# Rescheduling of the pipelined attention and FFN kernel: expert down-projections moved into the early phases through the work bank, the end of chunk-0 attention spread over phase G, and a shorter MLP phase

A Trainium2 kernel in raw Bass, reviewed for correctness before it was run.

## The reference

~~~python
import numpy as np
import jax
import jax.numpy as jnp
def _softmax(x, axis=-1):
    return jax.nn.softmax(x, axis=axis)
def _gelu(x):
    return jax.nn.gelu(x, approximate=True)
def _silu(x):
    return jax.nn.silu(x)
def _sigmoid(x):
    return jax.nn.sigmoid(x)
def _layernorm(x, axis=-1, eps=1e-05):
    m = jnp.mean(x, axis=axis, keepdims=True)
    v = jnp.var(x, axis=axis, keepdims=True)
    return (x - m) / jnp.sqrt(v + eps)
def _scatter_add(tgt, idx, src, axis=0):
    return tgt.at[idx].add(src)
def _segment_sum(src, seg, n):
    return jax.ops.segment_sum(src, seg, n)
kernel_name = 'mk_prb_d1_jaxref_r8_21286a'
def setup_inputs(seed: int=0):
    np.random.seed(seed)
    _w = jnp.asarray
    def _L0_attn_setup():
        import jax, jax.numpy as jnp
        import numpy as np
        import math
        N_HEAD = 16
        N_EMBD = 128
        HEAD_DIM = N_EMBD // N_HEAD
        ROPE_BASE = 10000.0
        def _rope_cos_sin(T, dh, dtype):
            inv_freq = 1.0 / ROPE_BASE ** (jnp.arange(0, dh, 2, dtype=jnp.float32) / dh)
            freqs = jnp.arange(T, dtype=jnp.float32)[:, None] * inv_freq[None, :]
            cos = jnp.repeat(jnp.cos(freqs), 2, axis=-1).astype(dtype)
            sin = jnp.repeat(jnp.sin(freqs), 2, axis=-1).astype(dtype)
            return (cos, sin)
        def _apply_rope(x, cos, sin):
            x_even = x[..., ::2]
            x_odd = x[..., 1::2]
            x_rot = jnp.stack((-x_odd, x_even), axis=-1).reshape(x.shape)
            return x * cos + x_rot * sin
        key = jax.random.key(seed)
        k1, k2, k3 = jax.random.split(key, 3)
        B, T, C = (2, 256, N_EMBD)
        x = jax.random.normal(k1, (B, T, C), dtype=jnp.float32)
        Wqkv = jax.random.normal(k2, (C, 3 * C), dtype=jnp.float32) * (1.0 / math.sqrt(C))
        Wproj = jax.random.normal(k3, (C, C), dtype=jnp.float32) * (1.0 / math.sqrt(C))
        return {'x': x, 'Wqkv': Wqkv, 'Wproj': Wproj}
    _L0_attn_in = _L0_attn_setup()
    def _L0_ffn_setup():
        import jax, jax.numpy as jnp
        import numpy as np
        B, T, D = (2, 256, 128)
        DCD = 512
        RET = 128
        NEXP = 512
        NKEYS = 64
        H = 4
        KPH = 8
        key = jax.random.key(seed)
        ks = jax.random.split(key, 10)
        s = lambda k, shape, scale: jax.random.normal(k, shape, jnp.float32) * scale
        return {'hidden_states': jax.random.normal(ks[0], (B, T, D), jnp.float32), 'Wg': s(ks[1], (D, DCD), 0.02), 'bg': jnp.zeros((DCD,), jnp.float32), 'Wu': s(ks[2], (D, DCD), 0.02), 'bu': jnp.zeros((DCD,), jnp.float32), 'Wd': s(ks[3], (DCD, D), 0.02), 'bd': jnp.zeros((D,), jnp.float32), 'Wq': s(ks[4], (D, RET * H), 0.02), 'keys': s(ks[5], (H, NKEYS, 2, RET // 2), 0.02), 'down_embed': s(ks[6], (NEXP, D), 0.02), 'up_embed': s(ks[7], (NEXP, D), 0.02)}
    _L0_ffn_in = _L0_ffn_setup()
    _d = {'L0_attn_x': _L0_attn_in['x'], 'L0_attn_Wqkv': _L0_attn_in['Wqkv'], 'L0_attn_Wproj': _L0_attn_in['Wproj'], 'L0_ffn_Wg': _L0_ffn_in['Wg'], 'L0_ffn_bg': _L0_ffn_in['bg'], 'L0_ffn_Wu': _L0_ffn_in['Wu'], 'L0_ffn_bu': _L0_ffn_in['bu'], 'L0_ffn_Wd': _L0_ffn_in['Wd'], 'L0_ffn_bd': _L0_ffn_in['bd'], 'L0_ffn_Wq': _L0_ffn_in['Wq'], 'L0_ffn_keys': _L0_ffn_in['keys'], 'L0_ffn_down_embed': _L0_ffn_in['down_embed'], 'L0_ffn_up_embed': _L0_ffn_in['up_embed']}
    _x0 = _d['L0_attn_x']
    _d['L0_attn_x'] = jax.random.normal(jax.random.fold_in(jax.random.key(seed), 1), (4, 1024, 128), dtype=_x0.dtype)
    del _x0
    return _d
def reference(L0_attn_x, L0_attn_Wqkv, L0_attn_Wproj, L0_ffn_Wg, L0_ffn_bg, L0_ffn_Wu, L0_ffn_bu, L0_ffn_Wd, L0_ffn_bd, L0_ffn_Wq, L0_ffn_keys, L0_ffn_down_embed, L0_ffn_up_embed):
    def _L0_attn_ref(x, Wqkv, Wproj):
        import jax, jax.numpy as jnp
        import numpy as np
        import math
        N_HEAD = 16
        N_EMBD = 128
        HEAD_DIM = N_EMBD // N_HEAD
        ROPE_BASE = 10000.0
        def _rope_cos_sin(T, dh, dtype):
            inv_freq = 1.0 / ROPE_BASE ** (jnp.arange(0, dh, 2, dtype=jnp.float32) / dh)
            freqs = jnp.arange(T, dtype=jnp.float32)[:, None] * inv_freq[None, :]
            cos = jnp.repeat(jnp.cos(freqs), 2, axis=-1).astype(dtype)
            sin = jnp.repeat(jnp.sin(freqs), 2, axis=-1).astype(dtype)
            return (cos, sin)
        def _apply_rope(x, cos, sin):
            x_even = x[..., ::2]
            x_odd = x[..., 1::2]
            x_rot = jnp.stack((-x_odd, x_even), axis=-1).reshape(x.shape)
            return x * cos + x_rot * sin
        B, T, C = x.shape
        H, Dh = (N_HEAD, HEAD_DIM)
        qkv = x @ Wqkv
        q, k, v = jnp.split(qkv, 3, axis=-1)
        Q = q.reshape(B, T, H, Dh).transpose(0, 2, 1, 3)
        K = k.reshape(B, T, H, Dh).transpose(0, 2, 1, 3)
        V = v.reshape(B, T, H, Dh).transpose(0, 2, 1, 3)
        cos, sin = _rope_cos_sin(T, Dh, x.dtype)
        Q = _apply_rope(Q, cos, sin)
        K = _apply_rope(K, cos, sin)
        scores = jnp.einsum('bhqd,bhkd->bhqk', Q, K) / math.sqrt(Dh)
        causal = jnp.tril(jnp.ones((T, T), dtype=bool))
        scores = jnp.where(causal, scores, jnp.finfo(scores.dtype).min)
        attn = jax.nn.softmax(scores, axis=-1)
        y = jnp.einsum('bhqk,bhkd->bhqd', attn, V)
        y = y.transpose(0, 2, 1, 3).reshape(B, T, C)
        return y @ Wproj
    def _L0_ffn_ref(hidden_states, Wg, bg, Wu, bu, Wd, bd, Wq, keys, down_embed, up_embed):
        import jax, jax.numpy as jnp
        import numpy as np
        B, T, D = (2, 256, 128)
        DCD = 512
        RET = 128
        NEXP = 512
        NKEYS = 64
        H = 4
        KPH = 8
        b, t, d = hidden_states.shape
        q = (hidden_states @ Wq).reshape(b, t, 2, H, RET // 2)
        sim = jnp.einsum('btphn,hkpn->pbthk', q, keys)
        sc, ix = jax.lax.top_k(sim, KPH)
        sx, sy = (sc[0], sc[1])
        ixx, ixy = (ix[0], ix[1])
        all_sc = (sx[..., :, None] + sy[..., None, :]).reshape(b, t, H, KPH * KPH)
        all_ix = (ixx[..., :, None] * NKEYS + ixy[..., None, :]).reshape(b, t, H, KPH * KPH)
        scores, pk = jax.lax.top_k(all_sc, KPH)
        idx = jnp.take_along_axis(all_ix, pk, axis=-1)
        de = down_embed[idx]
        ue = up_embed[idx]
        w = jnp.einsum('btd,bthkd->bthk', hidden_states, de)
        w = jax.nn.silu(w) * jax.nn.softmax(scores, axis=-1)
        experts_states = jnp.einsum('bthk,bthkd->btd', w, ue)
        mlp = jax.nn.silu(hidden_states @ Wg + bg) * (hidden_states @ Wu + bu) @ Wd + bd
        return mlp + experts_states
    x = L0_attn_x
    xn = _layernorm(x, axis=-1)
    x = x + _L0_attn_ref(xn, L0_attn_Wqkv, L0_attn_Wproj) + _L0_ffn_ref(xn, L0_ffn_Wg, L0_ffn_bg, L0_ffn_Wu, L0_ffn_bu, L0_ffn_Wd, L0_ffn_bd, L0_ffn_Wq, L0_ffn_keys, L0_ffn_down_embed, L0_ffn_up_embed)
    return x
_drawn_inputs = setup_inputs
def setup_inputs(seed=0):
    import zlib
    import numpy as np
    out = dict(_drawn_inputs(seed))
    spreads = {'L0_ffn_bg': (0.0, 0.8), 'L0_ffn_bu': (0.0, 0.8), 'L0_ffn_bd': (0.0, 0.1)}
    factors = {'L0_ffn_Wg': 4.415,
     'L0_ffn_Wu': 4.352,
     'L0_ffn_Wd': 3.952,
     'L0_ffn_Wq': 8.0,
     'L0_ffn_keys': 8.0,
     'L0_ffn_down_embed': 7.042,
     'L0_ffn_up_embed': 7.631}
    for name, (base, spread) in spreads.items():
        noise = np.random.default_rng([zlib.crc32(name.encode()), seed]).standard_normal(out[name].shape)
        drawn = base * np.exp(spread * noise) if base else spread * noise
        out[name] = jnp.asarray(drawn.astype(out[name].dtype))
    for name, factor in factors.items():
        out[name] = (out[name] * factor).astype(out[name].dtype)
    return out
~~~

## The kernel before

This version passed the check below.

Parts that the change does not touch are left out, as marked.

~~~python
import numpy as np
import concourse.bass as bass
from concourse import mybir
from contextlib import ExitStack
F32 = mybir.dt.float32
BF16 = mybir.dt.bfloat16
ALU = mybir.AluOpType
ACT = mybir.ActivationFunctionType
AX = mybir.AxisListType
START = 1
B, T, D = 4, 1024, 128
H, DH = 16, 8
F = 512
NEXP, NKEYS, RH, KPH = 512, 64, 4, 8
HALF = D // 2
P = 128
NT = T // P
CHUNK = 512
NC = T // CHUNK
TPC = CHUNK // P
NF = F // P
PAIRS = H // 2
GROUPS = H // 4
XI = NEXP // NKEYS
TERMS = [(0, 0), (0, 1), (1, 0), (0, 2), (1, 1), (2, 0)]
KQ = len(TERMS) * DH
ROWS = P // 2
SCALE = float(DH) ** -0.5
MASKED = -1.0e30
EPS = 1e-5
NCAND = 20
def max_units(c):
    units = []
    for i in range(c * TPC, (c + 1) * TPC):
        for k0 in range(0, P * (i + 1), CHUNK):
            w = min(CHUNK, P * (i + 1) - k0)
            n = max(1, CHUNK // w)
            units += [(i, k0, w, list(range(h + e, h + 2 * n, 2))) for h in range(0, H, 2 * n) for e in range(2)]
    return units
def exp_units(c):
    n = 1 + c
    groups = [(g, kt) for g in range(GROUPS) for kt in range((c + 1) * TPC)]
    return [(c * PRODUCTS[0] + k, g, kt, list(range(4 * g + j, 4 * g + j + n)), max(0, kt - c * TPC) * P)
            for k, (g, kt) in enumerate(groups) for j in range(0, 4, n)]
PRODUCTS = [GROUPS * (c + 1) * TPC for c in range(NC)]
def next_tasks():
    tasks = [("xT", c) for c in range(NC)]
    for n in range(NT + 1):
        if n < NT:
            tasks.append(("qkv", n))
        if n >= 1:
            tasks.append(("parts", n - 1))
    return tasks + mlp_tasks()
def mlp_tasks():
    tasks = [(kind, c, f) for c in range(NC) for kind in ("down", "gate") for f in range(NF)]
    return tasks + [("up", c, f) for c in range(NC) for f in range(NF)]
NEXT = {t: k for k, t in enumerate(next_tasks())}
NNEXT = len(NEXT)
NMLP = len(mlp_tasks())
READER = {t: "scalar" if t[0] in ("down", "gate") else "vector" for t in NEXT}
NREAD = {e: sum(r == e for r in READER.values()) for e in ("scalar", "vector")}
RETRIEVAL = [("sim", 0), ("top", 1.5), ("cand", 2.5), ("best", 3.5), ("dif", 4.3), ("weights", 5),
             ("zsum", 6.2), ("zinv", 7), ("keep", 9), ("inside", 14), ("clip", 15)]
STAGES = [kind for kind, _ in RETRIEVAL]
def reads(t):
    return sum(READER[u] == READER[t] for u in NEXT if NEXT[u] <= NEXT[t])
EARLY = 14
PHASES = [("B", len(max_units(0)), 0.7), ("E", EARLY, 0.7), ("C", len(exp_units(0)), 1.2), ("G", 8, 1.0),
          ("D", len(exp_units(1)), 1.25), ("M", NMLP, 1.0)]
def build_slots():
    slots = {}
    line, now, begin = [], 0.0, {}
    for phase, steps, length in PHASES:
        begin[phase] = now
        for k in range(steps):
            line.append((now, phase, k))
            now += length
    total = now
    def put(phase, step, *tasks):
        slots.setdefault((phase, step), []).extend(tasks)
    def put_at(time, *tasks):
        time %= total
        _, phase, k = next((e for e in line if e[0] >= time), line[0])
        put(phase, k, *tasks)
    for n, (phase, start, slack) in enumerate(RETRIEVE_AT):
        for kind, after in RETRIEVAL:
            at = begin[phase] + start + (after if after < 8 else after + slack)
            if kind == "keep":
                for h in range(RH):
                    put_at(at + 1.2 * h, (kind, n, h))
            else:
                put_at(at, (kind, n))
    u = [len(exp_units(c)) for c in range(NC)]
    for e in range(NF):
        put_at(begin["C"] + EXPERTS_AT[0] + 2.4 * e, ("experts", 0, e))
        put_at(begin["D"] + EXPERTS_AT[1] + 2.5 * e, ("experts", 1, e))
        for c in range(NC):
            put("B", 1 + 18 * c + 3 * e, ("hidden", c, e))
    for g in range(GROUPS):
        at = (g + 1) * u[0] // GROUPS + 1
        put(*(("C", at) if at < u[0] else ("G", 0)), ("ycopy", 0, g))
        put(*(("C", at + 2) if at < u[0] else ("G", 1)), ("y", 0, g))
        at = (g + 1) * u[1] // GROUPS + 1
        put(*(("D", at) if at < u[1] else ("M", 0)), ("ycopy", 1, g))
        put(*(("D", at + 1) if at < u[1] else ("M", 1)), ("y", 1, g))
    put("G", 3, ("yT", 0))
    for e in range(NF + 1):
        put("D", 2 + e // 2, ("out", 0, e))
        put("M", 4 + e // 2, ("out", 1, e))
    put("D", 7, ("outT", 0))
    put("M", 3, ("yT", 1))
    put("M", 8, ("outT", 1))
    put("G", 0, ("ln",))
    put("G", 3, ("xn", 0), ("xT", 0))
    put("G", 5, ("xn", 1), ("xT", 1))
    for n in range(NT + 1):
        at = 3 + 48 * n // NT
        if n < NT:
            put("D", at, ("qkv", n))
        if n >= 1:
            put("D", at + 1, ("split", n - 1))
            put("D", at + 2, ("parts", n - 1))
    return slots
RETRIEVE_AT = [("M", 15, 0), ("B", 9, 0), ("B", 26, 0), ("C", 2, 0), ("C", 20, 0), ("C", 60, 0), ("D", 6, 4), ("D", 30, 4)]
EXPERTS_AT = (22, 60)
SLOTS = build_slots()
MAXIMA = {("B", k): [k] for k in range(len(max_units(0)))}
MAXIMA.update({("E", k): [len(MAXIMA) + k] for k in range(EARLY)})
_done = len(MAXIMA)
_left = len(max_units(0)) + len(max_units(1)) - _done
MAXIMA.update({("C", k): range(_done + _left * k // len(exp_units(0)), _done + _left * (k + 1) // len(exp_units(0)))
               for k in range(len(exp_units(0)))})
PREPARE = ("ln", "xn", "xT", "qkv", "split", "parts")
def is_next(phase, t):
    return t[0] in PREPARE or phase == "M" and t[0] in STAGES
class Pass:
    def __init__(self, i, j, base=0):
        self.i, self.j = i, j
        self.base = base
        order = []
        for phase, steps, _ in PHASES:
            if phase in "EG" and i is not None:
                order.append(("negmaxT", "EG".index(phase)))
            for k in range(steps):
                order += [t for t in self.side(phase, k) if t[0] in ("sim", "experts", "y", "yT", "outT")
                          or t[0] in ("hidden", "out") and t[2] == (NF - 1 if t[0] == "hidden" else NF)]
        self.work = {t: k for k, t in enumerate(order)}
        filling = [t for phase, steps, _ in PHASES for k in range(steps) for t in self.side(phase, k)
                   if t in self.work or t[0] in ("hidden", "out")]
        for before, t in zip(filling, filling[1:]):
            assert t[0] not in ("hidden", "out") or t[2] == 0 or before == (t[0], t[1], t[2] - 1)
    def side(self, phase, step):
        return [t for t in SLOTS.get((phase, step), [])
                if (self.j if is_next(phase, t) else self.i) is not None and not (self.i is None and phase != "M")]
    def batch(self, phase, t):
        return self.j if is_next(phase, t) else self.i
FIRST = Pass(None, 0)
NFIRST = len(FIRST.work)
NWORK = len(Pass(0, 1).work)
ALONE = [("ln",), ("xn", 0), ("xT", 0), ("xn", 1), ("xT", 1)]
for _n in range(NT + 1):
    if _n < NT:
        ALONE.append(("qkv", _n))
    if _n >= 1:
        ALONE += [("split", _n - 1), ("parts", _n - 1)]
def loop_pass(i):
    return Pass(i, i + 1, NFIRST + i * NWORK)
LAST = Pass(B - 1, None, NFIRST + (B - 1) * NWORK)
class Steps:
    def __init__(self, engine, sem, per_pass):
        self.engine, self.sem, self.per, self.base, self.n, self.first = engine, sem, per_pass, 0, 0, 0
    def begin(self, p):
# ... lines 173 to 175 left out
        self.n = 0
    def mark(self, ins):
        ins.then_inc(self.sem, 1)
        self.n += 1
        return self.n
    def need(self, n):
        self.engine.wait_ge(self.sem, START + self.base + n)
    def end(self, p):
        if p.i is not None:
            assert self.n == (self.per if p.j is not None else self.per - self.first), (self.n, self.per, self.first)
def build(nc, x, wqkv, wproj, wg, bg, wu, bu, wd, bd, wq, keys, down, up, rope, out):
    ctx = ExitStack()
    with ctx:
        def sb(name, shape, dt=F32):
            return ctx.enter_context(nc.sbuf_tensor(name, shape, dt))
        def sem(name):
            return ctx.enter_context(nc.semaphore(name))
        parts_dram = nc.dram_tensor("parts_scratch", (2, 3, P, T), BF16, kind="Internal").ap()
        negmax_dram = nc.dram_tensor("negmax_scratch", (2, 3, PAIRS, T), BF16, kind="Internal").ap()
# ... lines 195 to 214 left out
        NPT = 3
# ... lines 216 to 238 left out
        VW = (H - 1) * (DH + 1) + 32
# ... lines 240 to 261 left out
        ND = RH * (KPH + XI + NKEYS)
# ... lines 263 to 278 left out
        work = ctx.enter_context(nc.psum_tensor("work", [P, CHUNK], F32))
        mbank = ctx.enter_context(nc.psum_tensor("mbank", [P, 2, CHUNK], F32))
        sbank = ctx.enter_context(nc.psum_tensor("sbank", [P, 4, CHUNK], F32))
        ybank = ctx.enter_context(nc.psum_tensor("ybank", [P, CHUNK], F32))
        workb = work[:, :].bitcast(BF16)
        max_banks = [mbank[:, 0, :], mbank[:, 1, :], sbank[:, 2, :], sbank[:, 3, :]]
        NMB = len(max_banks)
# ... lines 286 to 332 left out
        NLOAD = 15
        NCONST = 11
        NSTACK = (len(TERMS) * 2 + 1) * 2
        NU = [len(exp_units(c)) for c in range(NC)]
        NM = [len(max_units(c)) for c in range(NC)]
        UNITS, MUNITS = sum(NU), sum(NM)
        PRODS = sum(PRODUCTS)
        SETUP = [downT[:, t * P:(t + 1) * P] for t in range(NF)]
        for h in range(RH):
            SETUP += [wqT[:, :], keysT[:, :], wsim[:, 0, h, :], wsim[:, 1, h, :]]
        def filled(e, p, t):
            e.wait_ge(work_filled, START + p.base + p.work[t] + 1)
        def copied(e, p, t):
            e.wait_ge(work_copied, START + p.base + p.work[t] + 1)
        def filled_before(e, p, t=None):
            e.wait_ge(work_filled, START + p.base + (p.work[t] + 1 if t else 0))
        def next_ready(e, b, t):
            e.wait_ge(next_filled, START + b * NNEXT + NEXT[t] + 1)
        def score_banks(k, heads):
            n = len(heads)
# ... lines 353 to 356 left out
        def _(sp):
# ... lines 358 to 370 left out
            ]:
                sp.dma_start(dst, src, allow_slow_non_contiguous=True).then_inc(weights_loaded, 16)
            for s in (x_loaded, res_loaded, parts_stored, parts_loaded, negmax_stored, negmax_loaded,
                      out_stored, xnT_moved, v_moved):
                sp.sem_inc(s, START)
            def load_rows(dst, batch, n0, n1, loaded):
                sp.dma_start(dst, batch[:, :, n0:n1, :].rearrange("b p n d -> (b p) n d")).then_inc(loaded, 16)
            def run(p, rows, next_rows, out_rows):
                i, j = p.i, p.j
# ... lines 380 to 382 left out
                if i is not None:
                    sp.wait_ge(work_copied, START + p.base)
                    load_rows(xres[:, :, :], rows, 0, TPC, res_loaded)
                    for c in range(NC):
                        cols = slice(c * CHUNK, (c + 1) * CHUNK)
                        copied(sp, p, ("negmaxT", c))
                        sp.dma_start(negmax_dram.rearrange("h s j t -> (h s j) t")[:, cols], negmaxT[:, :])\
                            .then_inc(negmax_stored, 16)
                        sp.wait_ge(negmax_stored, START + (i * NC + c + 1) * 16)
                        for hh in range(2):
                            r = HALF * hh + KQ
                            sp.dma_start(qs[r:r + 3, :, cols], negmax_dram[hh][:, :, cols])\
                                .then_inc(negmax_loaded, 16)
                    copied(sp, p, ("outT", 0))
                    sp.dma_start(out_rows[:, :, 0:TPC, :].rearrange("b p n d -> (b p) n d"), osb[:, :, :])\
                        .then_inc(out_stored, 16)
                    load_rows(xres[:, :, :], rows, TPC, NT, res_loaded)
                if j is not None:
                    sp.wait_ge(next_read_vector, START + j * NREAD["vector"] + reads(("parts", NT - 1)))
                    for s in range(3):
                        for a in range(2):
                            sp.dma_start(parts_dram[a, s], partsT[:, a, s, :]).then_inc(parts_stored, 16)
                    sp.wait_ge(scores_filled, START + j * UNITS)
                    sp.dma_start(xnT[:, :], xnT_next[:, :]).then_inc(xnT_moved, 16)
                    sp.wait_ge(parts_stored, START + (j + 1) * (6 * 16))
                    for t, pair in enumerate(TERMS):
                        for a, dst in ((0, qs), (1, ks)):
                            for hh in range(2):
                                src = parts_dram[a, pair[a]].rearrange("(j h d) t -> h d j t", h=2, d=DH)[hh]
                                r = HALF * hh + DH * t
                                sp.dma_start(dst[r:r + DH, :, :], src).then_inc(parts_loaded, 16)
                    for hh in range(2):
                        r = HALF * hh + KQ
# ... lines 416 to 425 left out
            run(LAST, x_v[B - 1:B], None, o_v[B - 1:B])
            sp.wait_ge(out_stored, START + B * NC * 16)
        @block.gpsimd
        def _(pool):
# ... lines 430 to 433 left out
            for m in (ident, identb):
                g.affine_select(out=m[:, :], in_=m[:, :], pattern=[[-1, P]], compare_op=ALU.not_equal, fill=1.0,
                                base=0, channel_multiplier=1).then_inc(consts_made, 1)
            g.affine_select(out=mask_qk[:, :], in_=mask_qk[:, :], pattern=[[-1, P]], compare_op=ALU.is_ge,
                            fill=MASKED, base=0, channel_multiplier=1).then_inc(consts_made, 1)
            g.affine_select(out=mask_kq[:, :], in_=mask_kq[:, :], pattern=[[1, P]], compare_op=ALU.is_ge,
                            fill=MASKED, base=0, channel_multiplier=-1).then_inc(consts_made, 1)
            g.memset(half_neg[:, :], -0.5).then_inc(consts_made, 1)
            g.memset(eps[:, :], EPS).then_inc(consts_made, 1)
# ... lines 443 to 504 left out
            def run(p):
                steps.begin(p)
                if p is FIRST:
                    for t in ALONE:
                        task(p, "D", t)
                for phase, count, _ in PHASES:
                    for k in range(count):
                        for t in p.side(phase, k):
                            task(p, phase, t)
                steps.end(p)
# ... lines 515 to 519 left out
        def _(act):
            a = nc.scalar
            for n, dst in enumerate(SETUP):
                act.wait_ge(setup_filled, n + 1)
                a.activation(dst, work[:, 0:dst.shape[-1]], ACT.Copy).then_inc(setup_copied, 1)
            act.wait_ge(weights_loaded, 16 * NLOAD)
            act.wait_ge(consts_made, NCONST)
            for s in (yT4_ready, edif_ready, probs_ready, next_read_scalar, work_copied):
                act.sem_inc(s, START)
            def task(p, phase, t):
                kind, b = t[0], p.batch(phase, t)
                if kind in ("negmaxT", "sim", "yT") or kind == "hidden" and t in p.work:
                    filled(act, p, t)
                if kind == "negmaxT":
                    act.wait_ge(negmax_stored, START + (b * NC + t[1]) * 16)
                    a.activation(negmaxT[:, :], workb[0:3 * H, 0:CHUNK], ACT.Copy).then_inc(work_copied, 1)
                elif kind == "sim":
                    n = t[1]
                    act.wait_ge(dif_ready, START + b * NT + n)
                    act.wait_ge(pairs_ready, START + (b * NT + n) * RH)
                    a.activation(sim[:, :, :], work[:, :].rearrange("p (g k) -> p g k", k=NKEYS), ACT.Copy)\
                        .then_inc(work_copied, 1)
                elif kind == "weights":
                    n = t[1]
                    act.wait_ge(dif_ready, START + b * NT + n + 1)
                    act.wait_ge(weighed, START + (b * NT + n) * RH)
                    a.activation(edif[:, :], dif[:, :], ACT.Exp).then_inc(edif_ready, 1)
                elif kind == "ycopy":
                    k = t[1] * GROUPS + t[2]
                    act.wait_ge(probs_used, START + b * PRODS + sum(PRODUCTS[:t[1]])
                                + (t[2] + 1) * PRODUCTS[t[1]] // GROUPS)
                    filled_before(act, p, ("y", (k - 1) // GROUPS, (k - 1) % GROUPS) if k else None)
                    a.activation(yT4[:, :], ybank[:, :], ACT.Copy).then_inc(yT4_ready, 1)
                elif kind == "yT":
                    a.activation(yT[:, :], work[:, :], ACT.Copy).then_inc(work_copied, 1)
                elif kind == "hidden" and t in p.work:
                    filled_before(act, p)
                    a.activation(hidden_sum[:, t[1], :], work[:, :], ACT.Identity, bias=bd_sb[:, 0:1])\
                        .then_inc(work_copied, 1)
            def silu(p, t):
                kind, c, f = t
                if p.i is not None:
                    filled_before(act, p, ("out", c, NF))
                next_ready(act, p.j, t)
                src = mbank[:, next_bank(t), :]
                if kind == "down":
                    a.activation(sexp[:, c, f, :], src, ACT.Silu).then_inc(next_read_scalar, 1)
                else:
                    a.activation(sgate[:, c, f, :], src, ACT.Silu, bias=bg_sb[:, f:f + 1])\
                        .then_inc(next_read_scalar, 1)
            def exponentials(p, c, n):
                prod, gr, kt, heads, q0 = exp_units(c)[n]
                k = sum(NU[:c]) + n
                act.wait_ge(scores_filled, START + p.i * UNITS + k + 1)
                act.wait_ge(probs_used, START + p.i * PRODS + max(prod + 1 - NPT, 0))
                j = heads[0] % 4
                a.activation(pT[:, prod % NPT, j:j + len(heads), q0:CHUNK], score_banks(k, heads)[:, :, q0:CHUNK],
                             ACT.Exp, scale=SCALE).then_inc(probs_ready, 1)
            def run(p):
                for phase, count, _ in PHASES:
                    for k in range(count):
                        if k == 0 and phase in "EG" and p.i is not None:
                            task(p, phase, ("negmaxT", "EG".index(phase)))
                        if phase in "CD" and p.i is not None:
                            exponentials(p, "CD".index(phase), k)
                        if phase == "M" and p.j is not None and READER[mlp_tasks()[k]] == "scalar":
                            silu(p, mlp_tasks()[k])
                        for t in p.side(phase, k):
                            task(p, phase, t)
            run(FIRST)
            with act.Fori(0, B - 1) as i:
                run(loop_pass(i))
            run(LAST)
        @block.vector
        def _(dve):
            v = nc.vector
            TOP_STEPS = 1 + 2 * RH + 4 + 2 + RH + 2
            steps = Steps(dve, dve_steps, NT + 5 * NT + (1 + 3) + (2 + 3) + NT * TOP_STEPS + NC * GROUPS)
            dve.wait_ge(weights_loaded, 16 * NLOAD)
            for s in (stats_done, xn_ready, qk_copied, parts_ready, max_read, negmax_ready, dif_ready,
                      zinv_ready, kept_ready, clipped_ready, next_read_vector, dve_steps):
                dve.sem_inc(s, START)
            def choose(p, phase, t):
                kind, n, b = t[0], t[1], p.batch(phase, t)
                xs, ys = top[:, 0:RH, :], top[:, RH:2 * RH, :]
                def wide(ap, w):
                    return ap.to_broadcast([P, RH, w])
                if kind == "top":
                    copied(dve, p, ("sim", n))
# ... lines 609 to 723 left out
            def task(p, phase, t):
# ... lines 725 to 731 left out
                if kind == "experts":
                    v.tensor_tensor(gT[:, t[1], t[2], :], work[:, :], sexp[:, t[1], t[2], :], ALU.mult)\
                        .then_inc(work_copied, 1)
                elif kind == "y":
                    gr = t[2]
# ... lines 737 to 739 left out
                    v.tensor_tensor(ytm[:, :, 4 * gr:4 * gr + 4, :], wv[:, :, :, 0:DH],
                                    yinv[:, :, :].unsqueeze(3).to_broadcast([P, TPC, 4, DH]), ALU.mult)\
                        .then_inc(work_copied, 1)
                elif kind == "outT":
                    c = t[1]
                    dve.wait_ge(res_loaded, START + 16 * (b * NC + c + 1))
                    dve.wait_ge(out_stored, START + 16 * (b * NC + c))
                    v.tensor_tensor(osb[:, :, :], work[:, :].rearrange("p (n d) -> p n d", d=D), xres[:, :, :],
                                    ALU.add).then_inc(work_copied, 1)
                elif kind == "out" and t in p.work:
                    v.tensor_tensor(oT[:, :], work[:, :], hidden_sum[:, t[1], :], ALU.add).then_inc(work_copied, 1)
            def max_unit(i, k, unit):
                it, k0, w, heads = unit
                dve.wait_ge(max_filled, START + i * MUNITS + k + 1)
# ... lines 754 to 756 left out
            def negated(p, c):
                dve.wait_ge(max_read, START + p.i * MUNITS + sum(NM[:c + 1]))
                n = slice(c * TPC, (c + 1) * TPC)
                m = pmax[:, n, 0, :]
# ... lines 761 to 803 left out
        def _(pe):
            t_ = nc.tensor
            pe.wait_ge(weights_loaded, 16 * NLOAD)
            pe.wait_ge(consts_made, NCONST)
            n = 0
            def setup_done(ins):
                nonlocal n
                ins.then_inc(setup_filled, 1)
                n += 1
                pe.wait_ge(setup_copied, n)
            for t in range(NF):
                setup_done(t_.transpose(work[:, 0:P], down_sb[:, t, :], ident[:, :]))
# ... lines 816 to 821 left out
            for s in (work_filled, max_filled, scores_filled, probs_used, next_filled):
                pe.sem_inc(s, START)
            def tokens(c):
                return slice(c * CHUNK, (c + 1) * CHUNK)
            def task(p, phase, t):
                kind, b = t[0], p.batch(phase, t)
                if kind in ("hidden", "out"):
                    c, e = t[1:]
                    last = NF - 1 if kind == "hidden" else NF
                    if e == 0:
                        pe.wait_ge(work_copied, START + p.base + p.work[kind, c, last])
                    if kind == "hidden":
                        pair = (wd_sb[:, e, :], hT[:, c, e, :])
                    elif e == 0:
                        pair = (wproj_sb[:, :], yT[:, :])
                    else:
                        pair = (up_sb[:, e - 1, :], gT[:, c, e - 1, :])
                    ins = t_.matmul(work[:, :], pair[0], pair[1], start=e == 0, stop=e == last)
                    if e == last:
                        ins.then_inc(work_filled, 1)
                    return
                if t not in p.work:
                    return
                pe.wait_ge(work_copied, START + p.base + p.work[t])
                if kind == "negmaxT":
                    pe.wait_ge(negmax_ready, START + b * NC + t[1] + 1)
                    for n in range(TPC):
                        ins = t_.transpose(workb[:, n * P:(n + 1) * P], negmax_pad[:, n, :], identb[:, :])
                elif kind == "sim":
                    n = t[1]
                    if phase == "M":
                        pe.wait_ge(xnT_moved, START + 16 * (b + 1))
                    ins = t_.matmul(work[:, :], xnT[:, n * P:(n + 1) * P],
                                    wsim[:, :, :, :].rearrange("p a h k -> p (a h k)"), start=True, stop=True)
                elif kind == "y":
                    k = t[1] * GROUPS + t[2]
                    pe.wait_ge(yT4_ready, START + b * NC * GROUPS + k + 1)
                    for n in range(TPC):
                        ins = t_.transpose(work[:, n * P:(n + 1) * P], yT4[:, n * P:(n + 1) * P], ident[:, :])
                elif kind == "yT":
                    for n in range(TPC):
                        ins = t_.transpose(work[:, n * P:(n + 1) * P],
                                           ytm[:, n, :, :].rearrange("p h d -> p (h d)"), ident[:, :])
                elif kind == "experts":
                    pe.wait_ge(coef_ready, START + b * NT + (t[1] + 1) * TPC)
                    for n in range(TPC):
                        ins = t_.transpose(work[:, n * P:(n + 1) * P], coef[:, n, t[2] * P:(t[2] + 1) * P],
                                           ident[:, :])
                elif kind == "outT":
                    for n in range(TPC):
                        ins = t_.transpose(work[:, n * P:(n + 1) * P], oT[:, n * P:(n + 1) * P], ident[:, :])
                ins.then_inc(work_filled, 1)
            def ahead(b, t):
                kind, n, k = t[0], t[-1], NEXT[t]
                bank = mbank[:, k % 2, :]
                if k < 2:
                    pe.wait_ge(max_read, START + b * MUNITS)
                else:
                    before = [u for u in NEXT if NEXT[u] == k - 2][0]
                    if READER[before] == "scalar":
                        pe.wait_ge(next_read_scalar, START + b * NREAD["scalar"] + reads(before))
                    else:
                        pe.wait_ge(next_read_vector, START + b * NREAD["vector"] + reads(before))
                if kind == "xT":
                    pe.wait_ge(xn_ready, START + b * NT + (n + 1) * TPC)
                    for m in range(TPC):
                        ins = t_.transpose(bank[:, m * P:(m + 1) * P], xn[:, n * TPC + m, :], ident[:, :])
                elif kind == "qkv":
                    if n % TPC == 0:
                        pe.wait_ge(next_read_vector, START + b * NREAD["vector"] + reads(("xT", n // TPC)))
                    ins = t_.matmul(bank[:, 0:3 * D], xnT_next[:, n * P:(n + 1) * P], wqkv_sb[:, :],
                                    start=True, stop=True)
                elif kind == "parts":
                    pe.wait_ge(parts_ready, START + b * NT + n + 1)
                    for a in range(2):
                        for s in range(3):
                            m = 3 * a + s
                            ins = t_.transpose(mbankb[k % 2][:, m * P:(m + 1) * P],
                                               parts[:, n % 2, s, a * D:(a + 1) * D], identb[:, :])
                else:
                    w = {"down": downT, "gate": wg_sb, "up": wu_sb}[kind]
                    ins = t_.matmul(bank, w[:, n * P:(n + 1) * P], xnT[:, tokens(t[1])], start=True, stop=True)
                ins.then_inc(next_filled, 1)
            def side(p, phase, k):
                for t in p.side(phase, k):
                    if t in NEXT:
                        ahead(p.j, t)
                    else:
                        task(p, phase, t)
            def max_unit(i, k, unit):
                it, k0, w, heads = unit
                if k >= NMB:
                    pe.wait_ge(max_read, START + i * MUNITS + k - NMB + 1)
                elif k == 0:
                    pe.wait_ge(next_read_vector, START + (i + 1) * NREAD["vector"])
                for s, h in enumerate(heads):
                    r = slice(HALF * (h % 2), HALF * (h % 2) + ROWS)
                    diag = k0 + w == P * (it + 1)
                    ins = t_.matmul(max_banks[k % NMB][:, s * w:(s + 1) * w], qs[r, h // 2, it * P:(it + 1) * P],
                                    ks[r, h // 2, k0:k0 + w], start=True, stop=not diag)
                    if diag:
                        ins = t_.matmul(max_banks[k % NMB][:, (s + 1) * w - P:(s + 1) * w], identb[:, :],
                                        mask_qk[:, :], start=False, stop=True)
                ins.then_inc(max_filled, 1)
            def scores(i, c, k, unit):
                _, gr, kt, heads, q0 = unit
                pe.wait_ge(probs_ready, START + i * UNITS + max(k - 1, sum(NU[:c])))
                banks = score_banks(k, heads)
                for j, h in enumerate(heads):
                    r = slice(HALF * (h % 2), HALF * (h % 2) + ROWS)
                    diag = kt >= c * TPC
                    ins = t_.matmul(banks[:, j, q0:CHUNK], ks[r, h // 2, kt * P:(kt + 1) * P],
                                    qs[r, h // 2, c * CHUNK + q0:(c + 1) * CHUNK], start=True, stop=not diag)
                    if diag:
                        ins = t_.matmul(banks[:, j, q0:q0 + P], identb[:, :], mask_kq[:, :], start=False, stop=True)
                ins.then_inc(scores_filled, 1)
            def values(i, c, m):
                n = NU[c] // PRODUCTS[c]
                prod, gr, kt, _, q0 = exp_units(c)[m * n]
                pe.wait_ge(probs_ready, START + i * UNITS + sum(NU[:c]) + (m + 1) * n)
                if kt == 0:
                    pe.wait_ge(yT4_ready, START + i * NC * GROUPS + c * GROUPS + gr)
                last = kt == (c + 1) * TPC - 1
                for j in range(4):
                    v0 = (4 * gr + j) * (DH + 1)
                    ins = t_.matmul(ybank[32 * j:32 * j + 32, q0:CHUNK], vaug[:, kt, v0:v0 + 32],
                                    pT[:, prod % NPT, j, q0:CHUNK], start=kt == 0, stop=last)
                ins.then_inc(probs_used, 1)
            units = max_units(0) + max_units(1)
            def attention(p, c):
                i = p.i
                pe.wait_ge(negmax_loaded, START + (i * NC + c + 1) * 2 * 16)
                if c == 0:
                    pe.wait_ge(v_moved, START + 16 * (i + 1))
                pairs = exp_units(c)
                base = sum(NU[:c])
                for n, unit in enumerate(pairs):
                    maxima = list(MAXIMA.get(("CD"[c], n), []))
                    for m in maxima[:1]:
                        max_unit(i, m, units[m])
                    scores(i, c, base + n, unit)
                    for m in maxima[1:2]:
                        max_unit(i, m, units[m])
                    done = (n - 1) // (NU[c] // PRODUCTS[c]) - 1
                    if n % (NU[c] // PRODUCTS[c]) == 1 and done >= 0:
                        values(i, c, done)
                    for m in maxima[2:]:
                        max_unit(i, m, units[m])
                    side(p, "CD"[c], n)
                values(i, c, PRODUCTS[c] - 1)
            def run(p):
                if p is FIRST:
                    for t in ALONE:
                        if t in NEXT:
                            ahead(p.j, t)
                else:
                    pe.wait_ge(parts_loaded, START + (p.i + 1) * (NSTACK * 16))
                    for phase, steps, _ in PHASES:
                        if phase in "EG":
                            task(p, phase, ("negmaxT", "EG".index(phase)))
                        if phase in "BEG":
                            for k in range(steps):
                                for m in MAXIMA.get((phase, k), []):
                                    max_unit(p.i, m, units[m])
                                side(p, phase, k)
                        if phase in "CD":
                            attention(p, "CD".index(phase))
                if p.j is not None:
                    pe.wait_ge(xnT_moved, START + 16 * (p.j + 1))
                for k, t in enumerate(mlp_tasks()):
                    if p.j is not None:
                        ahead(p.j, t)
                    side(p, "M", k)
            run(FIRST)
            with pe.Fori(0, B - 1) as i:
                run(loop_pass(i))
            run(LAST)
_INS = ['L0_attn_x', 'L0_attn_Wqkv', 'L0_attn_Wproj', 'L0_ffn_Wg', 'L0_ffn_bg', 'L0_ffn_Wu', 'L0_ffn_bu', 'L0_ffn_Wd',
        'L0_ffn_bd', 'L0_ffn_Wq', 'L0_ffn_keys', 'L0_ffn_down_embed', 'L0_ffn_up_embed']
def rope_table():
    inv = np.float32(1.0) / np.float32(10000.0) ** (np.arange(0, DH, 2, dtype=np.float32) / np.float32(DH))
    angle = np.arange(T, dtype=np.float32)[:, None] * inv[None, :].astype(np.float32)
    cos = np.repeat(np.cos(angle), 2, axis=-1)
    sin = np.repeat(np.sin(angle), 2, axis=-1) * np.tile(np.array([-1.0, 1.0], np.float32), DH // 2)
    return np.stack([cos, sin]).astype(np.float32)
def kernel(**inputs):
    import concourse.bacc as bacc
# ... lines 1009 to 1012 left out
    args = [nc.dram_tensor(n, a.shape, mybir.dt.from_np(a.dtype), kind="ExternalInput").ap()
            for n, a in arrays.items()]
    out = nc.dram_tensor("out_0", (B, T, D), F32, kind="ExternalOutput").ap()
# ... lines 1016 to 1018 left out
~~~

## The change

The change rebalances the static schedule across engines. The eight expert `down` matmuls leave the MLP phase and run in phase B of the batch's own pass through the `work` bank, so the MLP phase shrinks from 24 steps to 16. The last `LATE = 12` chunk-0 score units move into phase G, which then overlaps the max hand-off and the next batch's layer norm and transposes. Retrieval, hidden, split and output tasks get new slots to fit the new phase lengths.

~~~diff
--- before.py
+++ after.py
@@ -51,23 +51,24 @@
         if n >= 1:
             tasks.append(("parts", n - 1))
     return tasks + mlp_tasks()
 def mlp_tasks():
-    tasks = [(kind, c, f) for c in range(NC) for kind in ("down", "gate") for f in range(NF)]
+    tasks = [("gate", c, f) for c in range(NC) for f in range(NF)]
     return tasks + [("up", c, f) for c in range(NC) for f in range(NF)]
 NEXT = {t: k for k, t in enumerate(next_tasks())}
 NNEXT = len(NEXT)
 NMLP = len(mlp_tasks())
-READER = {t: "scalar" if t[0] in ("down", "gate") else "vector" for t in NEXT}
+READER = {t: "scalar" if t[0] == "gate" else "vector" for t in NEXT}
 NREAD = {e: sum(r == e for r in READER.values()) for e in ("scalar", "vector")}
 RETRIEVAL = [("sim", 0), ("top", 1.5), ("cand", 2.5), ("best", 3.5), ("dif", 4.3), ("weights", 5),
              ("zsum", 6.2), ("zinv", 7), ("keep", 9), ("inside", 14), ("clip", 15)]
 STAGES = [kind for kind, _ in RETRIEVAL]
 def reads(t):
     return sum(READER[u] == READER[t] for u in NEXT if NEXT[u] <= NEXT[t])
+LATE = 12
 EARLY = 14
-PHASES = [("B", len(max_units(0)), 0.7), ("E", EARLY, 0.7), ("C", len(exp_units(0)), 1.2), ("G", 8, 1.0),
-          ("D", len(exp_units(1)), 1.25), ("M", NMLP, 1.0)]
+PHASES = [("B", len(max_units(0)), 0.7), ("E", EARLY, 0.7), ("C", len(exp_units(0)) - LATE, 1.4), ("G", LATE, 0.9),
+          ("D", len(exp_units(1)), 1.25), ("M", NMLP, 1.35)]
 def build_slots():
     slots = {}
     line, now, begin = [], 0.0, {}
     for phase, steps, length in PHASES:
@@ -94,43 +95,53 @@
     for e in range(NF):
         put_at(begin["C"] + EXPERTS_AT[0] + 2.4 * e, ("experts", 0, e))
         put_at(begin["D"] + EXPERTS_AT[1] + 2.5 * e, ("experts", 1, e))
         for c in range(NC):
-            put("B", 1 + 18 * c + 3 * e, ("hidden", c, e))
+            put(*(("B", HIDDEN_AT + e), ("E", 2 + 3 * e))[c], ("hidden", c, e))
+            put("B", DOWN_AT + 2 * (NF * c + e), ("down", c, e))
+    last_c = u[0] - LATE
+    def c_step(k):
+        return ("C", k) if k < last_c else ("G", k - last_c)
     for g in range(GROUPS):
         at = (g + 1) * u[0] // GROUPS + 1
-        put(*(("C", at) if at < u[0] else ("G", 0)), ("ycopy", 0, g))
-        put(*(("C", at + 2) if at < u[0] else ("G", 1)), ("y", 0, g))
+        put(*(c_step(at) if at < u[0] else ("D", 0)), ("ycopy", 0, g))
+        put(*(c_step(at + 2) if at < u[0] else ("D", 1)), ("y", 0, g))
         at = (g + 1) * u[1] // GROUPS + 1
         put(*(("D", at) if at < u[1] else ("M", 0)), ("ycopy", 1, g))
         put(*(("D", at + 1) if at < u[1] else ("M", 1)), ("y", 1, g))
-    put("G", 3, ("yT", 0))
+    put("D", 4, ("yT", 0))
     for e in range(NF + 1):
-        put("D", 2 + e // 2, ("out", 0, e))
+        put("D", 5 + e // 2, ("out", 0, e))
         put("M", 4 + e // 2, ("out", 1, e))
-    put("D", 7, ("outT", 0))
+    put("D", 10, ("outT", 0))
     put("M", 3, ("yT", 1))
     put("M", 8, ("outT", 1))
-    put("G", 0, ("ln",))
-    put("G", 3, ("xn", 0), ("xT", 0))
-    put("G", 5, ("xn", 1), ("xT", 1))
+    put("C", last_c - 6, ("ln",))
+    put("G", 0, ("xn", 0))
+    put("G", 3, ("xT", 0))
+    put("G", 2, ("xn", 1))
+    put("G", 6, ("xT", 1))
     for n in range(NT + 1):
-        at = 3 + 48 * n // NT
+        at = 1 + 50 * n // NT
+        if n >= 1:
+            put("D", at - 1, ("split", n - 1))
         if n < NT:
             put("D", at, ("qkv", n))
         if n >= 1:
-            put("D", at + 1, ("split", n - 1))
-            put("D", at + 2, ("parts", n - 1))
+            put("D", at + 1, ("parts", n - 1))
     return slots
-RETRIEVE_AT = [("M", 15, 0), ("B", 9, 0), ("B", 26, 0), ("C", 2, 0), ("C", 20, 0), ("C", 60, 0), ("D", 6, 4), ("D", 30, 4)]
-EXPERTS_AT = (22, 60)
+RETRIEVE_AT = [("M", 9.5, 0), ("B", 4.5, 0), ("B", 20, 0), ("C", 2, 0), ("C", 20, 0), ("G", 1, 0), ("D", 10, 0),
+               ("D", 28, 0)]
+EXPERTS_AT = (23, 50)
+HIDDEN_AT, DOWN_AT = 31, 13
 SLOTS = build_slots()
 MAXIMA = {("B", k): [k] for k in range(len(max_units(0)))}
 MAXIMA.update({("E", k): [len(MAXIMA) + k] for k in range(EARLY)})
 _done = len(MAXIMA)
 _left = len(max_units(0)) + len(max_units(1)) - _done
-MAXIMA.update({("C", k): range(_done + _left * k // len(exp_units(0)), _done + _left * (k + 1) // len(exp_units(0)))
-               for k in range(len(exp_units(0)))})
+_steps = len(exp_units(0)) - LATE
+MAXIMA.update({("C", k): range(_done + _left * k // _steps, _done + _left * (k + 1) // _steps)
+               for k in range(_steps)})
 PREPARE = ("ln", "xn", "xT", "qkv", "split", "parts")
 def is_next(phase, t):
     return t[0] in PREPARE or phase == "M" and t[0] in STAGES
 class Pass:
@@ -141,9 +152,9 @@
         for phase, steps, _ in PHASES:
             if phase in "EG" and i is not None:
                 order.append(("negmaxT", "EG".index(phase)))
             for k in range(steps):
-                order += [t for t in self.side(phase, k) if t[0] in ("sim", "experts", "y", "yT", "outT")
+                order += [t for t in self.side(phase, k) if t[0] in ("sim", "down", "experts", "y", "yT", "outT")
                           or t[0] in ("hidden", "out") and t[2] == (NF - 1 if t[0] == "hidden" else NF)]
         self.work = {t: k for k, t in enumerate(order)}
         filling = [t for phase, steps, _ in PHASES for k in range(steps) for t in self.side(phase, k)
                    if t in self.work or t[0] in ("hidden", "out")]
@@ -527,9 +538,9 @@
             for s in (yT4_ready, edif_ready, probs_ready, next_read_scalar, work_copied):
                 act.sem_inc(s, START)
             def task(p, phase, t):
                 kind, b = t[0], p.batch(phase, t)
-                if kind in ("negmaxT", "sim", "yT") or kind == "hidden" and t in p.work:
+                if kind in ("negmaxT", "sim", "down", "yT") or kind == "hidden" and t in p.work:
                     filled(act, p, t)
                 if kind == "negmaxT":
                     act.wait_ge(negmax_stored, START + (b * NC + t[1]) * 16)
                     a.activation(negmaxT[:, :], workb[0:3 * H, 0:CHUNK], ACT.Copy).then_inc(work_copied, 1)
@@ -549,8 +560,11 @@
                     act.wait_ge(probs_used, START + b * PRODS + sum(PRODUCTS[:t[1]])
                                 + (t[2] + 1) * PRODUCTS[t[1]] // GROUPS)
                     filled_before(act, p, ("y", (k - 1) // GROUPS, (k - 1) % GROUPS) if k else None)
                     a.activation(yT4[:, :], ybank[:, :], ACT.Copy).then_inc(yT4_ready, 1)
+                elif kind == "down":
+                    filled_before(act, p)
+                    a.activation(sexp[:, t[1], t[2], :], work[:, :], ACT.Silu).then_inc(work_copied, 1)
                 elif kind == "yT":
                     a.activation(yT[:, :], work[:, :], ACT.Copy).then_inc(work_copied, 1)
                 elif kind == "hidden" and t in p.work:
                     filled_before(act, p)
@@ -561,13 +575,9 @@
                 if p.i is not None:
                     filled_before(act, p, ("out", c, NF))
                 next_ready(act, p.j, t)
                 src = mbank[:, next_bank(t), :]
-                if kind == "down":
-                    a.activation(sexp[:, c, f, :], src, ACT.Silu).then_inc(next_read_scalar, 1)
-                else:
-                    a.activation(sgate[:, c, f, :], src, ACT.Silu, bias=bg_sb[:, f:f + 1])\
-                        .then_inc(next_read_scalar, 1)
+                a.activation(sgate[:, c, f, :], src, ACT.Silu, bias=bg_sb[:, f:f + 1]).then_inc(next_read_scalar, 1)
             def exponentials(p, c, n):
                 prod, gr, kt, heads, q0 = exp_units(c)[n]
                 k = sum(NU[:c]) + n
                 act.wait_ge(scores_filled, START + p.i * UNITS + k + 1)
@@ -579,10 +589,10 @@
                 for phase, count, _ in PHASES:
                     for k in range(count):
                         if k == 0 and phase in "EG" and p.i is not None:
                             task(p, phase, ("negmaxT", "EG".index(phase)))
-                        if phase in "CD" and p.i is not None:
-                            exponentials(p, "CD".index(phase), k)
+                        if phase in "CGD" and p.i is not None:
+                            exponentials(p, int(phase == "D"), k + (NU[0] - LATE if phase == "G" else 0))
                         if phase == "M" and p.j is not None and READER[mlp_tasks()[k]] == "scalar":
                             silu(p, mlp_tasks()[k])
                         for t in p.side(phase, k):
                             task(p, phase, t)
@@ -852,8 +862,11 @@
                     if phase == "M":
                         pe.wait_ge(xnT_moved, START + 16 * (b + 1))
                     ins = t_.matmul(work[:, :], xnT[:, n * P:(n + 1) * P],
                                     wsim[:, :, :, :].rearrange("p a h k -> p (a h k)"), start=True, stop=True)
+                elif kind == "down":
+                    ins = t_.matmul(work[:, :], downT[:, t[2] * P:(t[2] + 1) * P], xnT[:, tokens(t[1])],
+                                    start=True, stop=True)
                 elif kind == "y":
                     k = t[1] * GROUPS + t[2]
                     pe.wait_ge(yT4_ready, START + b * NC * GROUPS + k + 1)
                     for n in range(TPC):
@@ -898,9 +911,9 @@
                             m = 3 * a + s
                             ins = t_.transpose(mbankb[k % 2][:, m * P:(m + 1) * P],
                                                parts[:, n % 2, s, a * D:(a + 1) * D], identb[:, :])
                 else:
-                    w = {"down": downT, "gate": wg_sb, "up": wu_sb}[kind]
+                    w = {"gate": wg_sb, "up": wu_sb}[kind]
                     ins = t_.matmul(bank, w[:, n * P:(n + 1) * P], xnT[:, tokens(t[1])], start=True, stop=True)
                 ins.then_inc(next_filled, 1)
             def side(p, phase, k):
                 for t in p.side(phase, k):
@@ -947,29 +960,28 @@
                     ins = t_.matmul(ybank[32 * j:32 * j + 32, q0:CHUNK], vaug[:, kt, v0:v0 + 32],
                                     pT[:, prod % NPT, j, q0:CHUNK], start=kt == 0, stop=last)
                 ins.then_inc(probs_used, 1)
             units = max_units(0) + max_units(1)
-            def attention(p, c):
-                i = p.i
-                pe.wait_ge(negmax_loaded, START + (i * NC + c + 1) * 2 * 16)
-                if c == 0:
+            def attention(p, phase):
+                i, c = p.i, int(phase == "D")
+                n0, n1 = {"C": (0, NU[0] - LATE), "G": (NU[0] - LATE, NU[0]), "D": (0, NU[1])}[phase]
+                if phase in "CD":
+                    pe.wait_ge(negmax_loaded, START + (i * NC + c + 1) * 2 * 16)
+                if phase == "C":
                     pe.wait_ge(v_moved, START + 16 * (i + 1))
-                pairs = exp_units(c)
-                base = sum(NU[:c])
-                for n, unit in enumerate(pairs):
-                    maxima = list(MAXIMA.get(("CD"[c], n), []))
+                for n in range(n0, n1):
+                    maxima = list(MAXIMA.get((phase, n - n0), []))
                     for m in maxima[:1]:
                         max_unit(i, m, units[m])
-                    scores(i, c, base + n, unit)
-                    for m in maxima[1:2]:
+                    scores(i, c, sum(NU[:c]) + n, exp_units(c)[n])
+                    for m in maxima[1:]:
                         max_unit(i, m, units[m])
                     done = (n - 1) // (NU[c] // PRODUCTS[c]) - 1
                     if n % (NU[c] // PRODUCTS[c]) == 1 and done >= 0:
                         values(i, c, done)
-                    for m in maxima[2:]:
-                        max_unit(i, m, units[m])
-                    side(p, "CD"[c], n)
-                values(i, c, PRODUCTS[c] - 1)
+                    side(p, phase, n - n0)
+                if n1 == NU[c]:
+                    values(i, c, PRODUCTS[c] - 1)
             def run(p):
                 if p is FIRST:
                     for t in ALONE:
                         if t in NEXT:
@@ -978,15 +990,15 @@
                     pe.wait_ge(parts_loaded, START + (p.i + 1) * (NSTACK * 16))
                     for phase, steps, _ in PHASES:
                         if phase in "EG":
                             task(p, phase, ("negmaxT", "EG".index(phase)))
-                        if phase in "BEG":
+                        if phase in "BE":
                             for k in range(steps):
                                 for m in MAXIMA.get((phase, k), []):
                                     max_unit(p.i, m, units[m])
                                 side(p, phase, k)
-                        if phase in "CD":
-                            attention(p, "CD".index(phase))
+                        if phase in "CGD":
+                            attention(p, phase)
                 if p.j is not None:
                     pe.wait_ge(xnT_moved, START + 16 * (p.j + 1))
                 for k, t in enumerate(mlp_tasks()):
                     if p.j is not None:
~~~

## The check

The check is the build for the chip, then a run in the instruction-level simulator with its race detector on. The run must end, and the outputs must be finite and agree with the reference within bounds. The ways it can end:

A. it passes
B. a data race: two accesses to the same memory (SBUF, PSUM or DRAM) that nothing orders, a PSUM bank conflict among them
C. a semaphore race: a wait that different increments can meet, or an increment or clear that is not ordered with a wait and can change what the wait sees
D. deadlock or hang: instructions wait on each other for ever, whether the build finds the cycle, the simulator stops, or the run times out
E. NaN or inf turns up in an output or on the way
F. wrong values: finite, but they differ from the reference by more than the check allows
G. a read of memory that was never written or still holds another tile's data, or an access out of bounds
H. the build refuses the kernel: no space, an operand or instruction that the hardware rules do not allow, or a check of the builder such as low-precision accumulation
I. the chip stops the program with an error

## The review, before the run

**Counts after the change.** `max_units` gives 44 + 108 = 152 units, and `exp_units` gives 64 + 64. Phases have B 44, E 14, C 52, G 12, D 64 and M 16 steps. `NEXT` holds xT 0–1, qkv/parts 2–17, gate 18–25 and up 26–33. `NREAD` is 8 scalar and 26 vector.

**`down` in B.** PE reads `xnT` after the earlier `xnT_moved` wait. SP overwrites `xnT` only after `scores_filled` reaches `j * UNITS`, which is later in PE order. ACT writes `sexp` and increments `work_copied`. PE waits on that before filling `experts`, and DVE reads `sexp` after that fill. The previous pass's `experts` reads are ordered through the same chain. Safe.

**Accumulation in `work`.** Hidden 0 occupies B31–B34 and hidden 1 E2–E11. Out 0 occupies D5–D7 and out 1 M4–M6. `sim` falls at B7, B29, C2, G2, about D8 and M8, and `down` at B13–B27. Nothing interrupts an open group, so the assert in `Pass` holds.

**Phase G.** All 94 remaining max units fit in the 52 C steps. Chunk-0 scores go on to step 63, and `values` runs at n = 53, 57 and 61, then once at the end. Product 12 needs ycopy (0, 2), which is at C49. The first D product needs ycopy (0, 3), which is at D0. xT 0 and xT 1 wait for all `max_read` before touching `mbank`. Safe as far as the visible code goes.

**qkv/split/parts order.** The D slots emit qkv0, qkv1, parts0, qkv2 and so on, in `NEXT` order. Each split now precedes the following qkv, which tightens the order. The pool and DVE bodies are partly hidden, so some doubt remains there.

**Retrieval wrap.** `keep` for tile 0 now straddles M14, M15, B0 and B1. `is_next` gives batch j in M, and the next pass uses batch i in B, which is the same batch. The visible semaphores count by `b * NT + n`.

**MLP phase, the least trusted place.** `silu` still begins with `filled_before(act, p, ("out", c, NF))`. The old list had 8 chunk-0 tasks first, so ACT met this wait for c = 1 at step 8. The new list has `gate` (0, 0..3) at steps 0–3 and `gate` (1, 0..3) at steps 4–7, so ACT meets it at step 4.

The slots for the output are unchanged: `put("M", 4 + e // 2, ("out", 1, e))`. The final matmul, out (1, 4), is in M6. Only that one increments `work_filled`, by `if e == last: ins.then_inc(work_filled, 1)`.

PE runs `ahead(p.j, t)` before `side(p, "M", k)` at each step. Following the first loop pass (i = 0, j = 1):

- Steps 0–3: ACT reads gate (0, 0..3). It needs only out (0, 4), filled in D. It copies yT 1 at M3.
- Step 4: PE fills gate (1, 0), `NEXT` 22, bank 0, then issues out (1, 0) and out (1, 1). ACT waits for `work_filled` ≥ START + base + w + 1, where w = `p.work["out", 1, 4]`. After yT the semaphore stands one below that.
- Step 5: PE fills gate (1, 1), since gate (0, 3) has been read, then issues out (1, 2) and out (1, 3).
- Step 6: PE's `ahead` for gate (1, 2), `NEXT` 24, wants bank 0. It waits on `next_read_scalar` for `NEXT` 22: START + 8j + 5. ACT has supplied 8j + 4, and the fifth increment is the `silu` it is blocked on.

PE issues out (1, 4) only after that `ahead`. ACT therefore waits for PE's step-6 side work, and PE waits for ACT's step-4 read. No other instruction increments `next_read_scalar` after setup, and no other task can fill `work` meanwhile. The cycle closes.

The FIRST pass escapes because `p.i is None` skips the wait. LAST escapes because `p.j is None`. The three loop passes do not escape. The old order was safe because PE passed M6 before anything waited on ACT's step-8 read.

The wait was needed for `sexp`, which `silu` no longer writes. For `sgate`, the previous pass's `up` reads are already ordered before much earlier fills.

**Numerics.** The arithmetic is unchanged, with the same operands and activations.

Chances: A 3%, B 2%, C 1%, D 91%, E 0.5%, F 1%, G 0.5%, H 1%, I 0%.
Forecast: D

## The result

The version deadlocked.

~~~text
DeadlockException: Deadlock detected!
simulate(): machine quiescent with 22 timeline(s) still parked — deadlock:
  core 0 I-1966: parked on SemWait { wait: SyncWait { sync_type: semaphore, id: 111, ant_name: Some("work_filled"), wait_mode: sem_ge_reg, wait_value: None, wait_reg: Some("Activation_tmp_1962") }, receive_overhead_ns: 4 }
  core 0 I-239: parked on SemWait { wait: SyncWait { sync_type: semaphore, id: 112, ant_name: Some("work_copied"), wait_mode: sem_ge_reg, wait_value: None, wait_reg: Some("SP_tmp_236") }, receive_overhead_ns: 0 }
  core 0 I-4503: parked on SemWait { wait: SyncWait { sync_type: semaphore, id: 111, ant_name: Some("work_filled"), wait_mode: sem_ge_reg, wait_value: None, wait_reg: Some("DVE_tmp_4500") }, receive_overhead_ns: 7 }
  core 0 I-4505: parked on DeviceAcquire { device: Engine { engine: DVE, component: WAIT_STAGE }, role: OTHER, parts: DeviceParts { mask: 65535, mode: 0 } }
  core 0 I-7727: parked on DeviceAcquire { device: Engine { engine: PE, component: WAIT_STAGE }, role: OTHER, parts: DeviceParts { mask: 65535, mode: 0 } }
  core 0 I-7727: parked on SemWait { wait: SyncWait { sync_type: semaphore, id: 121, ant_name: Some("next_read_scalar"), wait_mode: sem_ge_reg, wait_value: None, wait_reg: Some("PE_tmp_7308") }, receive_overhead_ns: 29 }
  core 0 I-7728: parked on DeviceAcquire { device: Engine { engine: PE, component: WAIT_STAGE }, role: OTHER, parts: DeviceParts { mask: 65535, mode: 0 } }
  core 0 I-7730: parked on DeviceAcquire { device: Engine { engine: PE, component: WAIT_STAGE }, role: OTHER, parts: DeviceParts { mask: 65535, mode: 0 } }
  core 0 I-7732: parked on DeviceAcquire { device: Engine { engine: PE, component: WAIT_STAGE }, role: OTHER, parts: DeviceParts { mask: 65535, mode: 0 } }
  core 0 I-7734: parked on DeviceAcquire { device: Engine { engine: PE, component: WAIT_STAGE }, role: OTHER, parts: DeviceParts { mask: 65535, mode: 0 } }
  core 0 I-9161: parked on SemWait { wait: SyncWait { sync_type: semaphore, id: 112, ant_name: Some("work_copied"), wait_mode: sem_ge_reg, wait_value: None, wait_reg: Some("Pool_tmp_702") }, receive_overhead_ns: 8 }
  Core 0: PE waits for ACT, ACT waits for PE.
  The program has branches, so an instruction said to be still to come may never run.
  Core 0: PE is stuck at I-7727 (Matmult, kernel.py:916): next_read_scalar (Sem121) is 13 and must be >= 14. ACT I-1935 (Activation, kernel.py:579) adds 1 on each pass of its loop, and ACT is stuck in that loop at I-1966; 7 more instructions would add to it.
[cut]
~~~

## The repair

A later version passed the same check. Against the failing version:

~~~diff
--- before.py
+++ after.py
@@ -105,19 +105,19 @@
         at = (g + 1) * u[0] // GROUPS + 1
         put(*(c_step(at) if at < u[0] else ("D", 0)), ("ycopy", 0, g))
         put(*(c_step(at + 2) if at < u[0] else ("D", 1)), ("y", 0, g))
         at = (g + 1) * u[1] // GROUPS + 1
         put(*(("D", at) if at < u[1] else ("M", 0)), ("ycopy", 1, g))
         put(*(("D", at + 1) if at < u[1] else ("M", 1)), ("y", 1, g))
     put("D", 4, ("yT", 0))
     for e in range(NF + 1):
         put("D", 5 + e // 2, ("out", 0, e))
-        put("M", 4 + e // 2, ("out", 1, e))
+        put("M", 4 + e // 3, ("out", 1, e))
     put("D", 10, ("outT", 0))
     put("M", 3, ("yT", 1))
     put("M", 8, ("outT", 1))
     put("C", last_c - 6, ("ln",))
     put("G", 0, ("xn", 0))
     put("G", 3, ("xT", 0))
     put("G", 2, ("xn", 1))
     put("G", 6, ("xT", 1))
     for n in range(NT + 1):
~~~

## Why

The deadlock comes from three places that no longer fit together: the shortened `mlp_tasks()`, the unchanged slots for `("out", 1, e)`, and a wait kept in `silu`.

**The lines.** After the change the list begins with `tasks = [("gate", c, f) for c in range(NC) for f in range(NF)]`. Gate (0, 0..3) takes M steps 0–3 and gate (1, 0..3) takes steps 4–7. Before the change, `down` and `gate` of chunk 0 filled steps 0–7, so the first chunk-1 task came at step 8.

`silu` still opens with `filled_before(act, p, ("out", c, NF))`. For c = 1 this waits for the fill of `("out", 1, 4)`. The slot line `put("M", 4 + e // 2, ("out", 1, e))` puts e = 4 in M6, and only that matmul increments `work_filled`, under `if e == last:`.

**Code order.** On PE, each M step runs `ahead(p.j, t)` and then `side(p, "M", k)`. At step 6, `ahead` for gate (1, 2) therefore stands before out (1, 4). `ahead` first waits for the reader of the task two places back, which is gate (1, 0). On ACT, that read is the activation of step 4, and it stands after the wait on out (1, 4).

So PE at step 6 waits for ACT's step-4 read, while ACT at step 4 waits for a fill that PE issues later in step 6.

**The message.** `NREAD["scalar"]` is 8, and gate (1, 0) is the fifth scalar read. In the first loop trip j = 1, so PE needs START + 8·1 + 5 = 14. FIRST supplied 8 reads and the trip supplied gate (0, 0..3), so the semaphore holds 1 + 8 + 4 = 13. The tool prints "next_read_scalar (Sem121) is 13 and must be >= 14". It names PE at a Matmult in the `ahead` body and ACT parked on `work_filled`.

The value 13 alone would also fit an ACT stuck on the `yT` copy of M3. That is excluded: PE had to pass the `work_copied` wait of out (1, 0) at M4, which needs that copy, before reaching step 6.

FIRST escapes because `if p.i is not None` skips the wait, and LAST runs no `silu`. The parked DVE, SP and Pool waits on `work_filled` and `work_copied` fit engines held up behind the cycle. Their exact lines cannot all be placed, because parts are left out.

**The repair.** Its only changed line is `put("M", 4 + e // 3, ("out", 1, e))`. Outputs 0–2 now sit in M4 and outputs 3–4 in M5.

At step 5, `ahead` for gate (1, 1) needs only the read of gate (0, 3), which ACT makes at step 3. PE then issues out (1, 4), `work_filled` rises, and ACT can make the step-4 read that PE's step 6 waits for. This cures the cycle and drops no wait. M5 is the last step that works with two `mbank` slots alternating.

**Not settled.** Whether `silu` still needs the wait is open. It visibly covered `sexp`, which `silu` no longer writes, but the code that consumes `sgate` is left out. Removing the wait for `gate` would also break the cycle; not run.

## On a chip

Yes: each engine would wait for a semaphore increment that the other issues only later in its own order, and the Trainium skill's page "Debugging Trainium Hangs" lists unsatisfiable semaphore waits as a cause of hangs. The page "TensorE: Matmul & The Clock Gate" says matmuls stay in program order, so PE could not issue out (1, 4) ahead of the blocked gate matmul. No chip run is shown.

## The review in hindsight

The review was right about the deadlock, and the forecast letter matched. Its list of `sim` slots leaves out C15 and D23, where no accumulation group is open. The deciding step was to renumber the M steps and compare the unchanged `4 + e // 2` with the new position of gate (1, 0). It then placed `ahead` before `side` within PE's step 6. Its figures, ACT having supplied 8j + 4 against a need of START + 8j + 5, set a count of reads against a semaphore value. With START on both sides and j = 1 they are the 13 and 14 of the tool message.

One statement went further than the printed code. "For `sgate`, the previous pass's `up` reads are already ordered before much earlier fills" treats the instruction that consumes `sgate` as known, but that part of the DVE body is left out. The `READER` table shows only that `up` tasks are read by the vector engine. The forecast did not rest on this.

## What to carry to other kernels

When a task list that also serves as a time axis is shortened or reordered, recompute every slot given as a fixed step number and every wait that names a task in such a slot. For two engines linked by an n-deep bank rotation, a wait on the filler's work that the reader makes before its step-k read must be met by what the filler issues before its fill at step k + n; here that limit was M5, and the slot stood at M6. Where a step does the fill first and its side work second, count that order within the step too. Walk a middle trip as well as the first and last passes, which may skip the wait.
